# A change to a kernel

A Trainium2 kernel in raw Bass. Each change is traced through the code before it is run; then its result is given, and at the end why.

## The inputs

The reference program's inputs, by name, type and shape:

~~~text
x: float32 [2, 512, 256]
ctx_1024: float32 [2, 1024, 256]
fside_BxSxS2_0: float32 [2, 512, 1024]
mask_BxSxS2_if1: int32 [2, 512, 1024]
L0_xattn_Wq: float32 [256, 256]
L0_xattn_bq: float32 [256]
L0_xattn_Wk: float32 [256, 256]
L0_xattn_bk: float32 [256]
L0_xattn_Wv: float32 [256, 256]
L0_xattn_bv: float32 [256]
L0_xattn_Wo: float32 [256, 256]
L0_xattn_bo: float32 [256]
L0_ffn_w_router: float32 [256, 8]
L0_ffn_w_gating: float32 [256, 8]
L0_ffn_w_gate: float32 [8, 256, 1024]
L0_ffn_w_up: float32 [8, 256, 1024]
L0_ffn_w_down: float32 [8, 1024, 256]
L1_xattn_W: float32 [256, 512]
L1_xattn_b: float32 [256]
L1_ffn_router_w: float32 [256, 64]
L1_ffn_router_b: float32 [64]
L1_ffn_w1: float32 [64, 256, 64]
L1_ffn_b1: float32 [64, 64]
L1_ffn_w2: float32 [64, 64, 256]
L1_ffn_b2: float32 [64, 256]
L1_ffn_sw1: float32 [2, 256, 512]
L1_ffn_sb1: float32 [2, 512]
L1_ffn_sw2: float32 [2, 512, 256]
L1_ffn_sb2: float32 [2, 256]
L2_xattn_Wq: float32 [256, 256]
L2_xattn_bq: float32 [256]
L2_xattn_Wk: float32 [256, 256]
L2_xattn_bk: float32 [256]
L2_xattn_Wv: float32 [256, 256]
L2_xattn_bv: float32 [256]
L2_xattn_beta_risk: float32 []
L2_xattn_beta_prio: float32 []
L2_xattn_beta_impl: float32 []
L2_ffn_w12: float32 [8, 512, 256]
L2_ffn_w3: float32 [8, 256, 256]
L2_ffn_shared_w1: float32 [1024, 256]
L2_ffn_shared_w2: float32 [1024, 256]
L2_ffn_shared_w3: float32 [256, 1024]
L2_ffn_router_w: float32 [8, 256]
L2_ffn_expert_bias: float32 [8]
L3_xattn_Wg: float32 [256, 2]
L3_xattn_Wq: float32 [256, 256]
L3_xattn_Wk: float32 [256, 256]
L3_xattn_Wv: float32 [256, 256]
L3_xattn_Wo: float32 [256, 256]
L3_xattn_W1: float32 [256, 256]
L3_xattn_b1: float32 [256]
L3_xattn_W2: float32 [256, 256]
L3_xattn_b2: float32 [256]
L3_ffn_rhs: float32 [256, 256]
~~~

## The kernel

This version passes the check below. Parts that the changes do not touch are left out, as marked.

~~~python
from contextlib import ExitStack
import numpy as np
import concourse.bass as bass
from concourse import mybir
F32 = mybir.dt.float32
F32R = mybir.dt.float32r
BF16 = mybir.dt.bfloat16
ALU = mybir.AluOpType
ACT = mybir.ActivationFunctionType
X = mybir.AxisListType.X
P = 128
B, S, D = 2, 512, 256
SC = 1024
T = B * S
TC = T // P
CT = B * SC
KC = D // P
# ... lines 18 to 26 left out
E1, H1, K1 = 64, 64, 8
ES1, HS1 = 2, 512
PAIRS1 = E1 // 2
U1 = PAIRS1 + ES1 * HS1 // P
# ... lines 31 to 43 left out
def f32(ap):
    return ap.bitcast(F32)
def mm3(pe, out, lhs, rhs, start, stop):
    pe.matmul(out, lhs[0], rhs[0], start=start, stop=False, skip_group_check=True)
    pe.matmul(out, lhs[0], rhs[1], start=False, stop=False, skip_group_check=True)
    return pe.matmul(out, lhs[1], rhs[0], start=False, stop=stop, skip_group_check=True)
class Chain:
    def __init__(self, eng, sem):
        self.eng, self.sem, self.n, self.loop = eng, sem, 0, 0
    def step(self, ins):
        ins.then_inc(self.sem, 1)
        self.n += 1
    def wait(self):
        self.eng.wait_ge(self.sem, self.loop + self.n)
    def link(self, ins):
        self.step(ins)
        self.wait()
class Shared:
    pass
def allocate_shared(nc, ctx, g):
    def sb(name, shape, dt=F32):
        return ctx.enter_context(nc.sbuf_tensor(f"{name}_sb", shape, dt))
# ... lines 66 to 69 left out
    g.ident = sb("ident", [P, P])
# ... lines 71 to 77 left out
def row(g, name):
    a, b = ROWS[name]
    return g.bias_rows[:, a:b]
# ... lines 81 to 88 left out
        turned = ctx.enter_context(nc.psum_tensor("turned", [P, 2, KC * D], F32))
# ... lines 90 to 92 left out
        dve_steps = g.sem("load_dve_steps")
# ... lines 94 to 106 left out
            def _(act):
                for k in range(KC):
                    act.wait_ge(ctx_loaded[k], 16)
                    act.activation(g.ctxT_hi[:, k, :], ctxT[:, k, :], ACT.Copy).then_inc(ctx_hi_done, 1)
            @block.gpsimd
            def _(pool):
                pool.memset(g.eps[:, :], EPS)
# ... lines 114 to 151 left out
    g.xnT_hi = ctx.enter_context(nc.sbuf_tensor(f"xnT_hi_{tag}", [P, KC, T], F32R))
    g.xnT_lo = ctx.enter_context(nc.sbuf_tensor(f"xnT_lo_{tag}", [P, KC, T], F32R))
# ... lines 154 to 169 left out
    def sb(name, shape, dt=F32):
        return ctx.enter_context(nc.sbuf_tensor(f"{name}_{tag}", shape, dt))
# ... lines 172 to 174 left out
    turned_done = g.sem(f"turned_done_{tag}")
    moments_done, deviation_done = g.sem(f"moments_done_{tag}"), g.sem(f"deviation_done_{tag}")
    n = Shared()
    n.hi_done, n.lo_done = g.sem(f"norm_hi_done_{tag}"), g.sem(f"norm_lo_done_{tag}")
    def on_vector(dve):
        normalise_steps(dve, Chain(dve, own_steps), g, stats, mv, rstd, xn, moments_done, deviation_done, normal_done)
        for h in range(2):
            for k in range(KC):
                dve.wait_ge(n.hi_done, h * KC + k + 1)
                dve.tensor_tensor(g.xnT_lo[:, k, h * 512:(h + 1) * 512], turned[:, h, k, :],
                                  f32(g.xnT_hi[:, k, h * 512:(h + 1) * 512]), ALU.subtract).then_inc(n.lo_done, 1)
# ... lines 186 to 200 left out
    def wait_half(pe, h):
        pe.wait_ge(n.hi_done, KC * (h + 1))
        pe.wait_ge(n.lo_done, KC * (h + 1))
    n.on_vector, n.on_tensor, n.on_scalar, n.wait_half = on_vector, on_tensor, on_scalar, wait_half
# ... lines 205 to 207 left out
        turned = ctx.enter_context(nc.psum_tensor(f"turned_{tag}", [P, 2, KC, 4 * P], F32))
        norm = normaliser(nc, ctx, g, tag, turned)
# ... lines 210 to 213 left out
def split_weights(nc, g, ctx, tag, name, shape):
    def sb(n, dt):
        return ctx.enter_context(nc.sbuf_tensor(f"{name}_{n}_{tag}", shape, dt))
    return sb("raw", F32), sb("hi", F32R), sb("lo", F32R)
def l0_project_phase(nc, g, d):
    with ExitStack() as ctx:
        def sb(name, shape, dt=F32):
            return ctx.enter_context(nc.sbuf_tensor(name, shape, dt))
        w_raw, w_hi, w_lo = split_weights(nc, g, ctx, "p0", "wqkv0", [P, 3, KC, D])
        exact, rest = sb("kq_exact", [P, 3, 512]), sb("kq_rest", [P, 3, 512])
        parts = sb("kq_parts", [P, 3, 3, 512], BF16)
# ... lines 225 to 314 left out
def l0_attention_phase(nc, g, d):
    NR = B * GROUPS
    KT = SC // P
# ... lines 318 to 321 left out
    with ExitStack() as ctx:
        def sb(name, shape, dt=F32):
            return ctx.enter_context(nc.sbuf_tensor(name, shape, dt))
# ... lines 325 to 335 left out
        max_turned = ctx.enter_context(nc.psum_tensor("max_turned", [P, 512], F32))
# ... lines 337 to 339 left out
        exp_done = g.sem("exp_done")
# ... lines 341 to 345 left out
        dve_steps = g.sem("a0_dve_steps")
# ... lines 347 to 513 left out
    def sb(name, shape, dt=F32):
        return ctx.enter_context(nc.sbuf_tensor(name, shape, dt))
    NR = B * GROUPS
    o = g.out0 = Shared()
    o.w_raw, o.w_hi, o.w_lo = split_weights(nc, g, ctx, "o0", "wo0", [P, GROUPS, D])
# ... lines 519 to 521 left out
    o.loaded, o.split_done = g.sem("o0_loaded"), g.sem("o0_split_done")
# ... lines 523 to 529 left out
    last = r == B * GROUPS - 1
    sp.dma_start(g.out0.inverse_rows[:, r, :], g.out0.sums[:, r, :]).then_inc(g.out0.inverses_returned[last], 16)
def l0_output_phase(nc, g, d):
    NR = B * GROUPS
    o = g.out0
    with ExitStack() as ctx:
        def sb(name, shape, dt=F32):
            return ctx.enter_context(nc.sbuf_tensor(name, shape, dt))
        attn = sb("attn0", [P, 2, 512])
        attn_hi, attn_lo = sb("attn0_hi", [P, NR, 512], F32R), sb("attn0_lo", [P, NR, 512], F32R)
        inverse = ctx.enter_context(nc.psum_tensor("inverse0", [P, 4, 512], F32))
        out = ctx.enter_context(nc.psum_tensor("out0", [P, TC // 2, 2, D], F32))
        spread_done, attn_done = g.sem("spread0_done"), g.sem("attn0_done")
        hi_done, lo_done, out_done = g.sem("attn0_hi_done"), g.sem("attn0_lo_done"), g.sem("out0_done")
        with nc.Block() as block:
            @block.sync
            def _(sp):
                gather_sums(sp, g, NR - 1)
                sp.wait_ge(o.inverse_done, 2)
                return_inverses(sp, g, NR - 1)
            @block.scalar
            def _(act):
                for r in range(NR):
                    act.wait_ge(attn_done, r + 1)
                    act.activation(attn_hi[:, r, :], attn[:, r % 2, :], ACT.Copy).then_inc(hi_done, 1)
# ... lines 555 to 600 left out
def split_on_pool(pool, raw, hi, lo, loaded, split_done, load_count=16):
    pool.wait_ge(loaded, load_count)
    pool.tensor_copy(hi[:, :, :], raw[:, :, :]).then_inc(split_done, 1)
    pool.wait_ge(split_done, 1)
    pool.tensor_tensor(lo[:, :, :], raw[:, :, :], f32(hi[:, :, :]), ALU.subtract).then_inc(split_done, 1)
    pool.wait_ge(split_done, 2)
def router_logits(pe, logits, n, xT, w, k_first=True):
    for c in range(TC):
        t = slice(c * P, (c + 1) * P)
        for k in range(KC):
            last = mm3(pe, logits[:, c, 0:n], (xT[0][:, k, t], xT[1][:, k, t]),
                       (w[0][:, k, :], w[1][:, k, :]), c == 0 and k == 0, k == KC - 1)
    return last
def l0_router(nc, ctx, g, d, logits, logits_read):
    def sb(name, shape, dt=F32):
        return ctx.enter_context(nc.sbuf_tensor(name, shape, dt))
    N = 2 * E0
    w_raw, w_hi, w_lo = split_weights(nc, g, ctx, "r0", "wr0", [P, KC, N])
    top, shifted = sb("top0", [P, TC, 2]), sb("shifted0", [P, TC, 2, E0])
    exps, sums, inv = sb("exps0", [P, TC, 2, E0]), sb("sums_r0", [P, TC, 2]), sb("inv_r0", [P, TC, 2])
    both, total = sb("both0", [P, TC, E0]), sb("total0", [P, TC])
    loaded, split_done = g.sem("r0_loaded"), g.sem("r0_split_done")
    logits_done, shifted_done, exp_done = g.sem("logits0_done"), g.sem("shifted0_done"), g.sem("exp_r0_done")
    dve_steps = g.sem("r0_dve_steps")
    def on_sync(sp):
        sp.dma_start(w_raw[:, :, :], d["wr0"]).then_inc(loaded, 16)
    def on_gpsimd(pool):
        split_on_pool(pool, w_raw, w_hi, w_lo, loaded, split_done)
    def on_scalar(act):
        act.wait_ge(shifted_done, 1)
        act.activation(exps[:, :, 0, :], shifted[:, :, 0, :], ACT.Exp).then_inc(exp_done, 1)
        act.activation(exps[:, :, 1, :], shifted[:, :, 1, :], ACT.Exp, scale=10.0).then_inc(exp_done, 1)
    def on_tensor(pe):
        pe.wait_ge(split_done, 2)
        router_logits(pe, logits, N, (g.xnT_hi, g.xnT_lo), (w_hi, w_lo)).then_inc(logits_done, 1)
    def on_vector(dve):
        own = Chain(dve, dve_steps)
        dve.wait_ge(logits_done, 1)
        own.link(dve.tensor_reduce(top[:, :, :], logits[:, :, :].rearrange("p c (w e) -> p c w e", w=2), X, ALU.max))
        wide = [P, TC, E0]
# ... lines 641 to 660 left out
    r.on_sync, r.on_gpsimd, r.on_scalar, r.on_tensor, r.on_vector = on_sync, on_gpsimd, on_scalar, on_tensor, on_vector
    return r
def l2_router(nc, ctx, g, d, logits, logits_read):
    def sb(name, shape, dt=F32):
        return ctx.enter_context(nc.sbuf_tensor(name, shape, dt))
    w_raw, w_hi, w_lo = split_weights(nc, g, ctx, "r2", "wr2", [P, KC, E2])
    scores, biased = sb("scores2", [P, TC, E2]), sb("biased2", [P, TC, 2 * E2])
    largest, taken, left = sb("largest2", [P, TC, 8]), sb("taken2", [P, TC, 8]), sb("left2", [P, TC, 2 * E2])
    mask = sb("mask2", [P, TC, E2])
    loaded, split_done = g.sem("r2_loaded"), g.sem("r2_split_done")
    logits_done, scores_done, dve_steps = g.sem("logits2_done"), g.sem("scores2_done"), g.sem("r2_dve_steps")
    def on_sync(sp):
        sp.dma_start(w_raw[:, :, :], d["wr2"]).then_inc(loaded, 16)
    def on_gpsimd(pool):
        split_on_pool(pool, w_raw, w_hi, w_lo, loaded, split_done)
    def on_scalar(act):
        act.wait_ge(logits_done, 1)
        act.activation(scores[:, :, :], logits[:, :, 0:E2], ACT.Sigmoid).then_inc(scores_done, 1)
    def on_tensor(pe):
        pe.wait_ge(split_done, 2)
        router_logits(pe, logits, E2, (g.xnT_hi, g.xnT_lo), (w_hi, w_lo)).then_inc(logits_done, 1)
    def on_vector(dve):
        own = Chain(dve, dve_steps)
# ... lines 684 to 700 left out
    r.on_sync, r.on_gpsimd, r.on_scalar, r.on_tensor, r.on_vector = on_sync, on_gpsimd, on_scalar, on_tensor, on_vector
    return r
def gated_layer_phase(nc, g, d, tag, N, weights, make_router):
    FC = FU // P
    Q = 2 * FC
    with ExitStack() as ctx:
        def sb(name, shape, dt=F32):
            return ctx.enter_context(nc.sbuf_tensor(f"{name}_{tag}", shape, dt))
        def two(name, shape, dt=F32):
            return [sb(f"{name}{i}", shape, dt) for i in range(2)]
        gu_raw, gu_hi, gu_lo = two("gu_raw", [P, 2, KC, FU]), two("gu_hi", [P, 2, KC, FU], F32R), two("gu_lo", [P, 2, KC, FU], F32R)
        dn_raw, dn_hi, dn_lo = two("dn_raw", [P, FC, D]), two("dn_hi", [P, FC, D], F32R), two("dn_lo", [P, FC, D], F32R)
        h_hi, h_lo = two("h_hi", [P, FC, T], F32R), two("h_lo", [P, FC, T], F32R)
        silu, hidden = sb("silu", [P, 2, 512]), sb("hidden", [P, 2, 512])
        gate = ctx.enter_context(nc.psum_tensor(f"gate_{tag}", [P, 2, 512], F32))
        up = ctx.enter_context(nc.psum_tensor(f"up_{tag}", [P, 2, 512], F32))
        out = ctx.enter_context(nc.psum_tensor(f"out_{tag}", [P, TC // 2, 2, D], F32))
        def sem(name):
            return g.sem(f"{name}_{tag}")
        gu_loaded, dn_loaded = [sem("gu_loaded0"), sem("gu_loaded1")], [sem("dn_loaded0"), sem("dn_loaded1")]
        gu_hi_done, gu_lo_done, dn_hi_done, dn_lo_done = sem("gu_hi_done"), sem("gu_lo_done"), sem("dn_hi_done"), sem("dn_lo_done")
        gu_done, silu_done, hidden_done = sem("gu_done"), sem("silu_done"), sem("hidden_done")
        h_hi_done, h_lo_done = sem("h_hi_done"), sem("h_lo_done")
        out_done = sem("out_done")
        out_free = sem("out_free")
        norm = normaliser(nc, ctx, g, tag, out[:, :, :, :].rearrange("p (h k) j e -> p h k (j e)", h=2))
        router = make_router(nc, ctx, g, d, out[:, 0, :, :].rearrange("p j e -> p (j e)")[:, 0:TC * 16].rearrange("p (c n) -> p c n", c=TC), out_free)
# ... lines 728 to 735 left out
        with nc.Block() as block:
# ... lines 737 to 740 left out
                def load_dn(n, s):
                    sp.dma_start(dn_raw[s][:, :, :], weights[n, :, 2, :, :]).then_inc(dn_loaded[s], 16)
# ... lines 743 to 844 left out
            def _(dve):
                def period(n, s, uses, next_uses):
                    first = isinstance(n, int) and n == 0
# ... lines 848 to 853 left out
                    def low(q):
                        fc, half = divmod(q, 2)
# ... lines 856 to 867 left out
                    if not first:
                        dve.wait_ge(out_free, 4 * n)
                        for b in range(TC // 2):
                            dve.wait_ge(out_done, 4 * n + b + 1)
                            for j in range(2):
                                c = 2 * b + j
                                weight = g.cw[:, c, bass.ds(n - 1, 1)]
# ... lines 875 to 878 left out
def l1_shift_phase(nc, g, d):
    with ExitStack() as ctx:
        def sb(name, shape, dt=F32):
            return ctx.enter_context(nc.sbuf_tensor(name, shape, dt))
        w_raw, w_hi, w_lo = split_weights(nc, g, ctx, "s1", "wx1", [P, 2, KC, D])
        mean, mean_hi, mean_lo = sb("mean", [P, KC, B, P]), sb("mean_hi", [P, KC, B, P], F32R), sb("mean_lo", [P, KC, B, P], F32R)
        out = ctx.enter_context(nc.psum_tensor("out_s1", [P, TC // 2, 2, D], F32))
        loaded, hi_done, lo_done = g.sem("s1_loaded"), g.sem("s1_hi_done"), g.sem("s1_lo_done")
        mean_done, out_done, dve_steps = g.sem("mean_done"), g.sem("out_s1_done"), g.sem("s1_dve_steps")
        with nc.Block() as block:
            @block.sync
            def _(sp):
                sp.dma_start(w_raw[:, :, :, :], d["wx1"]).then_inc(loaded, 16)
            @block.scalar
            def _(act):
                act.wait_ge(mean_done, 1)
                act.activation(mean_hi[:, :, :, :], mean[:, :, :, :], ACT.Copy).then_inc(hi_done, 1)
                act.wait_ge(loaded, 16)
                act.activation(w_hi[:, :, :, :], w_raw[:, :, :, :], ACT.Copy).then_inc(hi_done, 1)
            @block.vector
            def _(dve):
                dve.tensor_scalar(mean[:, :, :, :], g.ctx_sum[:, :, :].rearrange("p k (b o) -> p k b o", o=1).to_broadcast([P, KC, B, P]),
                                  1.0 / SC, None, ALU.mult).then_inc(mean_done, 1)
                dve.wait_ge(hi_done, 1)
                dve.tensor_tensor(mean_lo[:, :, :, :], mean[:, :, :, :], f32(mean_hi[:, :, :, :]), ALU.subtract).then_inc(lo_done, 1)
                dve.wait_ge(hi_done, 2)
                dve.tensor_tensor(w_lo[:, :, :, :], w_raw[:, :, :, :], f32(w_hi[:, :, :, :]), ALU.subtract).then_inc(lo_done, 1)
# ... lines 906 to 911 left out
            def _(pe):
                pe.wait_ge(lo_done, 2)
                for m in range(TC // 2):
                    for j in range(2):
                        c = 2 * m + j
                        b, t = c * P // S, slice(c * P, (c + 1) * P)
                        for k in range(KC):
                            mm3(pe, out[:, m, j, :], (g.xnT_hi[:, k, t], g.xnT_lo[:, k, t]),
                                (w_hi[:, 0, k, :], w_lo[:, 0, k, :]), j == 0 and k == 0, False)
                        for k in range(KC):
# ... lines 922 to 1010 stand in the diff
            return ctx.enter_context(nc.sbuf_tensor(f"{name}_l1", shape, dt))
        def two(name, shape, dt=F32):
            return [sb(f"{name}{i}", shape, dt) for i in range(2)]
        up_raw, up_hi, up_lo = two("up_raw", [P, D + 1]), two("up_hi", [P, KC, P], F32R), two("up_lo", [P, KC, P], F32R)
        b1 = two("b1", [P, 1])
        dn_raw, dn_hi, dn_lo = two("dn_raw", [P, D]), two("dn_hi", [P, D], F32R), two("dn_lo", [P, D], F32R)
# ... lines 1017 to 1022 stand in the diff
        def sem(name):
            return g.sem(f"{name}_l1")
# ... lines 1025 to 1040 stand in the diff
                def load_up(n, s):
# ... lines 1042 to 1051 stand in the diff
                        load_up(2 * i + s + 2, s)
                        sp.wait_ge(dn_lo_done, 2 * i + s + 1)
                        load_dn(2 * i + s + 2, s)
            @block.tensor
            def _(pe):
                def period(n, s, uses, next_uses, pair):
                    first, has_up = isinstance(n, int) and n == 0, uses is not None
                    if has_up:
# ... lines 1060 to 1074 stand in the diff
                        pe.wait_ge(dn_lo_done, n)
                        pe.wait_ge(h_hi_done, Q * n)
                        pe.wait_ge(h_lo_done, Q * n)
# ... lines 1078 to 1091 stand in the diff
                    act.wait_ge(up_loaded[s], 16 * uses)
                    act.activation(b1[s][:, :], up_raw[s][:, D:D + 1], ACT.Copy)
                    act.activation(up_hi[s][:, :, :], up_raw[s][:, 0:D], ACT.Copy).then_inc(up_hi_done, 1)
                def period(n, s, uses, next_uses, pair):
                    if uses is None:
# ... lines 1097 to 1106 stand in the diff
                    silu_of(1)
                    act.wait_ge(down_free, n + 1)
                    high(0)
# ... lines 1110 to 1117 stand in the diff
                    pool.wait_ge(up_hi_done, n + 1)
                    pool.tensor_tensor(up_lo[s][:, :, :], up_raw[s][:, 0:D].rearrange("p (k f) -> p k f", k=KC), f32(up_hi[s][:, :, :]), ALU.subtract).then_inc(up_lo_done, 1)
                def period(n, s, uses, next_uses, pair):
                    if uses is None:
                        return
                    if not (isinstance(n, int) and n == 0):
                        pool.wait_ge(dn_lo_done, n)
                    if next_uses is not None:
                        split_up(n + 1, 1 - s)
                        pool.wait_ge(up_lo_done, n + 2)
                    if uses is not None:
# ... lines 1129 to 1152 stand in the diff
def project_phase(nc, g, d, tag, weights, bq, bk):
    with ExitStack() as ctx:
        w_raw, w_hi, w_lo = split_weights(nc, g, ctx, tag, "wqkv", [P, 3, KC, D])
        acc = ctx.enter_context(nc.psum_tensor(f"acc_{tag}", [P, 8, 512], F32))
        loaded, w_hi_done, w_lo_done = g.sem(f"w_loaded_{tag}"), g.sem(f"w_hi_done_{tag}"), g.sem(f"w_lo_done_{tag}")
        tile_done, hi_done, lo_done = g.sem(f"tile_done_{tag}"), g.sem(f"tile_hi_done_{tag}"), g.sem(f"tile_lo_done_{tag}")
# ... lines 1159 to 1168 left out
        with nc.Block() as block:
            @block.sync
            def _(sp):
                sp.dma_start(w_raw[:, :, :, :], weights).then_inc(loaded, 16)
            @block.tensor
            def _(pe):
                pe.wait_ge(w_hi_done, 1)
                pe.wait_ge(w_lo_done, 1)
                for n, (which, fc, t) in enumerate(tiles):
                    if n >= 8:
                        pe.wait_ge(lo_done, n - 7)
# ... lines 1180 to 1193 left out
            def _(act):
                act.wait_ge(loaded, 16)
                act.activation(w_hi[:, :, :, :], w_raw[:, :, :, :], ACT.Copy).then_inc(w_hi_done, 1)
                for n in range(len(tiles)):
                    hi, _, bias = place(n)
                    act.wait_ge(tile_done, n + 1)
                    if bias is None:
                        act.activation(hi, acc[:, n % 8, :], ACT.Copy).then_inc(hi_done, 1)
                    else:
                        act.activation(hi, acc[:, n % 8, :], ACT.Identity, bias=bias).then_inc(hi_done, 1)
# ... lines 1204 to 1212 left out
def attend_phase(nc, g, d, tag, phi, out_weight):
    NU = TC
    KT = SC // P
    SCALE = float(D) ** -0.5
    with ExitStack() as ctx:
        def sb(name, shape, dt=F32):
            return ctx.enter_context(nc.sbuf_tensor(f"{name}_{tag}", shape, dt))
        def two(name, shape, dt=F32):
# ... lines 1221 to 1224 left out
        neg_max, total, inverse = two("neg_max", [P, 1]), two("total", [P, 1]), two("inverse", [P, 1])
# ... lines 1226 to 1232 left out
        turned = ctx.enter_context(nc.psum_tensor(f"turned_p_{tag}", [P, KT, P], F32))
        out = ctx.enter_context(nc.psum_tensor(f"attn_out_{tag}", [P, D], F32, ))
        extra = ctx.enter_context(nc.psum_tensor(f"extra_{tag}", [P, 2, D], F32))
        def sem(name):
            return g.sem(f"{name}_{tag}")
        staged, scores_done, max_done, exp_done = sem("staged"), sem("scores_done"), sem("max_done"), sem("exp_done")
        turned_done, pT_hi_done, pT_lo_done, out_done = sem("turned_p_done"), sem("pT_hi_done"), sem("pT_lo_done"), sem("attn_out_done")
# ... lines 1240 to 1243 left out
        dve_steps = sem("attend_steps")
# ... lines 1245 to 1313 left out
                def exponentials(n, b):
                    act.wait_ge(max_done, n + 1)
                    src = biased[:, :] if phi is not None else scores[:, b, :]
                    act.activation(probs[:, :], src, ACT.Exp, bias=neg_max[b][:, :], scale=SCALE, accum_out=total[b][:, :]).then_inc(exp_done, 1)
# ... lines 1318 to 1384 left out
        def sb(name, shape, dt=F32):
            return ctx.enter_context(nc.sbuf_tensor(name, shape, dt))
        w_raw, w_hi, w_lo = split_weights(nc, g, ctx, "m3", "w12_3", [P, 2, KC, D])
        wg_raw, wg_hi, wg_lo = split_weights(nc, g, ctx, "m3", "wg3", [P, KC, 2])
        first_hi, first_lo = sb("first_hi", [P, B, KC, P], F32R), sb("first_lo", [P, B, KC, P], F32R)
        hidden = sb("hidden3", [P, KC, T])
        h_hi, h_lo = sb("h3_hi", [P, KC, T], F32R), sb("h3_lo", [P, KC, T], F32R)
# ... lines 1392 to 1396 left out
        loaded, hi_done, lo_done = g.sem("m3_loaded"), g.sem("m3_hi_done"), g.sem("m3_lo_done")
        first_done, votes_done, acc_done = g.sem("first_done"), g.sem("votes_done"), g.sem("acc3_done")
        gelu_done, h_hi_done, h_lo_done = g.sem("gelu_done"), g.sem("h3_hi_done"), g.sem("h3_lo_done")
        out_done, out_read, dve_steps = g.sem("out3_done"), g.sem("out3_read"), g.sem("m3_dve_steps")
# ... lines 1401 to 1403 left out
            def _(sp):
                sp.dma_start(w_raw[:, :, :, :], d["w12_3"]).then_inc(loaded, 16)
                sp.dma_start(wg_raw[:, :, :], d["wg3"]).then_inc(loaded, 16)
            @block.gpsimd
            def _(pool):
                own = Chain(pool, first_done)
                for b in range(B):
                    t = slice(b * S, b * S + 1)
                    own.link(pool.tensor_copy(first_hi[:, b, :, :], f32(g.xnT_hi[:, :, t]).to_broadcast([P, KC, P])))
                    own.link(pool.tensor_copy(first_lo[:, b, :, :], f32(g.xnT_lo[:, :, t]).to_broadcast([P, KC, P])))
# ... lines 1414 to 1470 left out
def int8_phase(nc, g, d, out_dram):
    with ExitStack() as ctx:
        def sb(name, shape, dt=F32):
            return ctx.enter_context(nc.sbuf_tensor(f"{name}_i8", shape, dt))
        xn = sb("xn", [P, TC, D])
        stats, mv, rstd = sb("stats", [P, TC, 6]), sb("mv", [P, TC, 2]), sb("rstd", [P, TC])
        step, inverse = sb("step", [P, TC]), sb("inverse", [P, TC])
        qT = sb("qT", [P, KC, T], BF16)
        scaled = sb("scaled", [P, TC, D])
        turned = ctx.enter_context(nc.psum_tensor("turned_i8", [P, 2, KC, 4 * P], F32))
        acc = ctx.enter_context(nc.psum_tensor("acc_i8", [P, TC // 2, 2, D], F32))
        own_steps, normal_done, rounded_done = g.sem("i8_steps"), g.sem("i8_normal_done"), g.sem("rounded_done")
        turned_done, qT_done, acc_done = g.sem("i8_turned_done"), g.sem("qT_done"), g.sem("i8_acc_done")
        x_done, stored = g.sem("x_done"), g.sem("stored")
        moments_done, deviation_done = g.sem("i8_moments_done"), g.sem("i8_deviation_done")
        with nc.Block() as block:
            @block.vector
            def _(dve):
# ... lines 1489 to 1496 left out
                for h in range(2):
                    part = xn[:, 4 * h:4 * h + 4, :]
# ... lines 1499 to 1525 left out
            def _(act):
                deviation(act, g, mv, rstd, moments_done, deviation_done)
                for h in range(2):
                    act.wait_ge(turned_done, h + 1)
                    act.activation(qT[:, :, h * 512:(h + 1) * 512], turned[:, h, :, :], ACT.Copy).then_inc(qT_done, 1)
            @block.sync
            def _(sp):
                for m in range(TC // 2):
                    sp.wait_ge(x_done, m + 1)
                    sp.dma_start(out_dram[:, 2 * m:2 * m + 2, :], g.x[:, 2 * m:2 * m + 2, :]).then_inc(stored, 16)
                sp.wait_ge(stored, 16 * (TC // 2))
def four_layers(nc, d, out_dram, upto=99):
    g = Shared()
    with ExitStack() as ctx:
        used = []
        def sem(name):
            used.append(nc.alloc_semaphore(name=name))
            return used[-1]
        g.sem = sem
# ... lines 1545 to 1561 left out
        with ExitStack() as turned:
            allocate_turned(nc, turned, g, "n1")
            g.cw = turned.enter_context(nc.sbuf_tensor("cw0", [P, TC, U0], F32))
# ... lines 1565 to 1567 left out
        with ExitStack() as turned:
            allocate_turned(nc, turned, g, "n2")
            normalise_phase(nc, g, "n2")
            l1_shift_phase(nc, g, d)
        if upto < 3:
# ... lines 1573 to 1584 stand in the diff
            g.kT_hi, g.kT_lo = [held.enter_context(nc.sbuf_tensor(f"kT_{h}_{tag}", [P, KC, CT], F32R)) for h in ("hi", "lo")]
            g.qT_hi, g.qT_lo = [held.enter_context(nc.sbuf_tensor(f"qT_{h}_{tag}", [P, KC, T], F32R)) for h in ("hi", "lo")]
            g.v_hi, g.v_lo = [held.enter_context(nc.sbuf_tensor(f"v_{h}_{tag}", [P, CT // P, D], F32R)) for h in ("hi", "lo")]
        nc.clear_and_free_semaphores(used)
        used.clear()
# ... lines 1590 to 1599 left out
        with ExitStack() as turned:
            allocate_turned(nc, turned, g, "n5")
            g.cw = turned.enter_context(nc.sbuf_tensor("cw2", [P, TC, U2], F32))
# ... lines 1603 to 1621 left out
        def _(sp):
            sp.dma_start(out_dram, g.x[:, :, :]).then_inc(stored, 16)
            sp.wait_ge(stored, 16)
def _chunked(w):
    return w.reshape(w.shape[0] // P, P, *w.shape[1:]).swapaxes(0, 1)
def _arrange(i):
# ... lines 1628 to 1656 left out
        u0 += units(i["L0_ffn_w_gate"][e], i["L0_ffn_w_up"][e], i["L0_ffn_w_down"][e])
    a["w_units0"] = np.stack(u0)
    w = i["L1_xattn_W"]
    a["wx1"] = np.stack([_chunked(w[:, :D].T), _chunked(w[:, D:].T)], axis=1)
    a["wr1"] = _chunked(i["L1_ffn_router_w"])
# ... lines 1662 to 1688 stand in the diff
    u2 = []
    for e in range(E2):
        w12 = i["L2_ffn_w12"][e]
        u2 += units(w12[:H2].T, w12[H2:].T, i["L2_ffn_w3"][e].T)
    u2 += units(i["L2_ffn_shared_w1"].T, i["L2_ffn_shared_w2"].T, i["L2_ffn_shared_w3"].T)
# ... lines 1694 to 1709 left out
~~~

## The check

Each version is built for the chip and then run in the instruction-level simulator with its race detector on. The run must end, and the outputs must be finite and agree with the reference within bounds. A version can fail by a data race, a semaphore race, a deadlock, NaN or inf, wrong values, a read of memory that it has not written, or a refusal by the build. The simulator fills memory that was never written with NaN and refuses most reads of bytes that still belong to an earlier tile.

## Change 1, to the kernel above

~~~diff
--- before.py
+++ after.py
@@ -922,89 +922,99 @@
                             last = mm3(pe, out[:, m, j, :], (mean_hi[:, k, b, :], mean_lo[:, k, b, :]),
                                        (w_hi[:, 1, k, :], w_lo[:, 1, k, :]), False, k == KC - 1)
                     last.then_inc(out_done, 1)
-def l1_router_phase(nc, g, d):
+def l1_router(nc, ctx, g, d, banks):
     HALF = E1 // 2
-    with ExitStack() as ctx:
-        def sb(name, shape, dt=F32):
-            return ctx.enter_context(nc.sbuf_tensor(name, shape, dt))
-        w_raw, w_hi, w_lo = split_weights(nc, g, ctx, "r1", "wr1", [P, KC, E1])
-        shifted, exps, left = sb("shifted1", [P, TC, E1]), sb("exps1", [P, TC, E1]), sb("left1", [P, TC, E1])
-        logit, top, largest = sb("logit1", [P, TC, E1]), sb("top1", [P, TC]), sb("largest1", [P, TC, 8])
-        total = sb("total1", [P, TC])
-        parts = sb("cw_parts", [P, TC, 2, 3, HALF], BF16)
-        ident16 = sb("ident16", [P, P], BF16)
-        logits = ctx.enter_context(nc.psum_tensor("logits1", [P, TC, E1], F32))
-        cw_turned = ctx.enter_context(nc.psum_tensor("cw_turned", [P, TC, P], F32))
-        parts_turned = ctx.enter_context(nc.psum_tensor("parts_turned", [P, 2, TC, P], BF16))
-        loaded, hi_done, lo_done = g.sem("r1_loaded"), g.sem("r1_hi_done"), g.sem("r1_lo_done")
-        logits_done, shifted_done, exp_done = g.sem("logits1_done"), g.sem("shifted1_done"), g.sem("exp_r1_done")
-        cw_done, turned_done, dve_steps = g.sem("cw1_done"), g.sem("cw1_turned_done"), g.sem("r1_dve_steps")
-        sel_loaded = g.sem("sel_loaded")
-        with nc.Block() as block:
-            @block.sync
-            def _(sp):
-                sp.dma_start(w_raw[:, :, :], d["wr1"]).then_inc(loaded, 16)
-                sp.dma_start(g.select[:, :, :], d["select"]).then_inc(sel_loaded, 16)
-                sp.wait_ge(sel_loaded, 16)
-            @block.gpsimd
-            def _(pool):
-                pool.memset(g.cwT[E1:E1 + ES1, :], 1.0)
-                pool.memset(g.cw_partsT[3 * HALF:3 * HALF + 1, :, :], 1.0)
-            @block.scalar
-            def _(act):
-                act.wait_ge(loaded, 16)
-                act.activation(w_hi[:, :, :], w_raw[:, :, :], ACT.Copy).then_inc(hi_done, 1)
-                act.wait_ge(shifted_done, 1)
-                act.activation(exps[:, :, :], shifted[:, :, :], ACT.Exp).then_inc(exp_done, 1)
-                act.wait_ge(turned_done, 1)
-                for h in range(2):
-                    act.activation(g.cw_partsT[0:3 * HALF, h, :], parts_turned[0:3 * HALF, h, :, :], ACT.Copy)
-            @block.tensor
-            def _(pe):
-                pe.wait_ge(hi_done, 1)
-                pe.wait_ge(lo_done, 1)
-                router_logits(pe, logits, E1, (g.xnT_hi, g.xnT_lo), (w_hi, w_lo)).then_inc(logits_done, 1)
-                pe.wait_ge(cw_done, 1)
-                for c in range(TC):
-                    pe.transpose(cw_turned[0:E1, c, :], exps[:, c, :], g.ident[:, :])
-                    for h in range(2):
-                        last = pe.transpose(parts_turned[0:3 * HALF, h, c, :], parts[:, c, h, :, :].rearrange("p a e -> p (a e)"), ident16[:, :])
-                last.then_inc(turned_done, 1)
-            @block.vector
-            def _(dve):
-                own = Chain(dve, dve_steps)
-                dve.wait_ge(hi_done, 1)
-                dve.tensor_tensor(w_lo[:, :, :], w_raw[:, :, :], f32(w_hi[:, :, :]), ALU.subtract).then_inc(lo_done, 1)
-                own.step(dve.tensor_copy(ident16[:, :], g.ident[:, :]))
-                dve.wait_ge(logits_done, 1)
-                own.link(dve.tensor_tensor(logit[:, :, :], logits[:, :, :], row(g, "rb1").rearrange("p (o e) -> p o e", o=1).to_broadcast([P, TC, E1]), ALU.add))
-                own.link(dve.tensor_reduce(top[:, :], logit[:, :, :], X, ALU.max))
-                wide = [P, TC, E1]
-                dve.tensor_tensor(shifted[:, :, :], logit[:, :, :], top[:, :].rearrange("p (c o) -> p c o", o=1).to_broadcast(wide), ALU.subtract).then_inc(shifted_done, 1)
-                dve.wait_ge(exp_done, 1)
-                own.link(dve.tensor_reduce(total[:, :], exps[:, :, :], X, ALU.add))
-                own.link(dve.reciprocal(total[:, :], total[:, :]))
-                own.link(dve.tensor_tensor(exps[:, :, :], exps[:, :, :], total[:, :].rearrange("p (c o) -> p c o", o=1).to_broadcast(wide), ALU.mult))
-                for c in range(TC):
-                    own.step(dve.max(largest[:, c, :], exps[:, c, :]))
-                own.wait()
-                for c in range(TC):
-                    own.step(dve.match_replace(left[:, c, :], largest[:, c, :], exps[:, c, :], 0.0))
-                own.wait()
-                own.link(dve.tensor_tensor(exps[:, :, :], exps[:, :, :], left[:, :, :], ALU.subtract))
-                own.link(dve.tensor_reduce(total[:, :], exps[:, :, :], X, ALU.add))
-                own.link(dve.reciprocal(total[:, :], total[:, :]))
-                own.link(dve.tensor_tensor(exps[:, :, :], exps[:, :, :], total[:, :].rearrange("p (c o) -> p c o", o=1).to_broadcast(wide), ALU.mult))
-                halves = exps[:, :, :].rearrange("p c (h e) -> p c h e", h=2)
-                rest = shifted[:, :, :].rearrange("p c (h e) -> p c h e", h=2)
-                own.link(dve.tensor_copy(parts[:, :, :, 0, :], halves))
-                own.link(dve.tensor_tensor(rest, halves, parts[:, :, :, 0, :], ALU.subtract))
-                own.link(dve.tensor_copy(parts[:, :, :, 1, :], rest))
-                dve.tensor_tensor(parts[:, :, :, 2, :], rest, parts[:, :, :, 1, :], ALU.subtract).then_inc(cw_done, 1)
-                dve.wait_ge(turned_done, 1)
-                dve.tensor_copy(g.cwT[0:E1, :], cw_turned[0:E1, :, :])
-def l1_units_phase(nc, g, d):
+    def sb(name, shape, dt=F32):
+        return ctx.enter_context(nc.sbuf_tensor(name, shape, dt))
+    w_raw, w_hi, w_lo = split_weights(nc, g, ctx, "r1", "wr1", [P, KC, E1])
+    shifted, exps, left = sb("shifted1", [P, TC, E1]), sb("exps1", [P, TC, E1]), sb("left1", [P, TC, E1])
+    logit, top, largest = sb("logit1", [P, TC, E1]), sb("top1", [P, TC]), sb("largest1", [P, TC, 8])
+    total = sb("total1", [P, TC])
+    parts = sb("cw_parts", [P, TC, 2, 3, HALF], BF16)
+    ident16 = sb("ident16", [P, P], BF16)
+    r = Shared()
+    r.cwT = sb("cwT", [P, T])
+    r.cw_partsT = sb("cw_partsT", [3 * HALF, 2, T], BF16)
+    logits = banks[:, 0, :].rearrange("p (c e) -> p c e", e=E1)
+    loaded, split_done, ready = g.sem("r1_loaded"), g.sem("r1_split_done"), g.sem("r1_constants_ready")
+    logits_done, shifted_done, exp_done = g.sem("logits1_done"), g.sem("shifted1_done"), g.sem("exp_r1_done")
+    parts_done, parts_turned, dve_steps = g.sem("cw_parts_done"), g.sem("cw_parts_turned"), g.sem("r1_dve_steps")
+    r.parts_copied, cw_turned, r.cw_copied = g.sem("cw_parts_copied"), g.sem("cw_turned_done"), g.sem("cw_copied")
+    own = None
+    wide = [P, TC, E1]
+    def on_sync(sp):
+        sp.dma_start(w_raw[:, :, :], d["wr1"]).then_inc(loaded, 16)
+    def on_gpsimd(pool):
+        split_on_pool(pool, w_raw, w_hi, w_lo, loaded, split_done)
+        pool.tensor_copy(ident16[:, :], g.ident[:, :]).then_inc(ready, 1)
+        pool.wait_ge(ready, 1)
+        pool.memset(r.cwT[E1:E1 + ES1, :], 1.0).then_inc(ready, 1)
+        pool.wait_ge(ready, 2)
+    def take_logits(pe):
+        pe.wait_ge(split_done, 2)
+        router_logits(pe, logits, E1, (g.xnT_hi, g.xnT_lo), (w_hi, w_lo)).then_inc(logits_done, 1)
+    def turn_parts(pe):
+        pe.wait_ge(parts_done, 1)
+        pe.wait_ge(ready, 2)
+        for h in range(2):
+            for c in range(TC):
+                last = pe.transpose(banks.bitcast(BF16)[0:3 * HALF, h, c * P:(c + 1) * P],
+                                    parts[:, c, h, :, :].rearrange("p a e -> p (a e)"), ident16[:, :])
+            last.then_inc(parts_turned, 1)
+    def turn_weights(pe):
+        for c in range(TC):
+            if c % 4 == 0:
+                pe.wait_ge(r.parts_copied, c // 4 + 1)
+            last = pe.transpose(banks[0:E1, c // 4, c % 4 * P:(c % 4 + 1) * P], exps[:, c, :], g.ident[:, :])
+        last.then_inc(cw_turned, 1)
+    def exponentials(act):
+        act.wait_ge(shifted_done, 1)
+        act.activation(exps[:, :, :], shifted[:, :, :], ACT.Exp).then_inc(exp_done, 1)
+    def copy_parts(act):
+        for h in range(2):
+            act.wait_ge(parts_turned, h + 1)
+            act.activation(r.cw_partsT[:, h, :], banks.bitcast(BF16)[0:3 * HALF, h, :], ACT.Copy).then_inc(r.parts_copied, 1)
+    def copy_weights(act):
+        act.wait_ge(cw_turned, 1)
+        act.activation(r.cwT[0:E1, :], banks[0:E1, :, :], ACT.Copy).then_inc(r.cw_copied, 1)
+    def shift_logits(dve):
+        nonlocal own
+        own = Chain(dve, dve_steps)
+        dve.wait_ge(logits_done, 1)
+        own.link(dve.tensor_tensor(logit[:, :, :], logits, row(g, "rb1").rearrange("p (o e) -> p o e", o=1).to_broadcast(wide), ALU.add))
+        own.link(dve.tensor_reduce(top[:, :], logit[:, :, :], X, ALU.max))
+        dve.tensor_tensor(shifted[:, :, :], logit[:, :, :], top[:, :].rearrange("p (c o) -> p c o", o=1).to_broadcast(wide), ALU.subtract).then_inc(shifted_done, 1)
+    def divide(dve):
+        own.link(dve.tensor_reduce(total[:, :], exps[:, :, :], X, ALU.add))
+        own.link(dve.reciprocal(total[:, :], total[:, :]))
+        own.link(dve.tensor_tensor(exps[:, :, :], exps[:, :, :], total[:, :].rearrange("p (c o) -> p c o", o=1).to_broadcast(wide), ALU.mult))
+    def find_largest(dve):
+        dve.wait_ge(exp_done, 1)
+        divide(dve)
+        for c in range(TC):
+            own.step(dve.max(largest[:, c, :], exps[:, c, :]))
+        own.wait()
+    def keep_largest(dve):
+        for c in range(TC):
+            own.step(dve.match_replace(left[:, c, :], largest[:, c, :], exps[:, c, :], 0.0))
+        own.wait()
+        own.link(dve.tensor_tensor(exps[:, :, :], exps[:, :, :], left[:, :, :], ALU.subtract))
+        divide(dve)
+    def split_parts(dve):
+        halves = exps[:, :, :].rearrange("p c (h e) -> p c h e", h=2)
+        rest = shifted[:, :, :].rearrange("p c (h e) -> p c h e", h=2)
+        own.link(dve.tensor_copy(parts[:, :, :, 0, :], halves))
+        own.link(dve.tensor_tensor(rest, halves, parts[:, :, :, 0, :], ALU.subtract))
+        own.link(dve.tensor_copy(parts[:, :, :, 1, :], rest))
+        dve.tensor_tensor(parts[:, :, :, 2, :], rest, parts[:, :, :, 1, :], ALU.subtract).then_inc(parts_done, 1)
+    r.on_sync, r.on_gpsimd = on_sync, on_gpsimd
+    r.take_logits, r.turn_parts, r.turn_weights = take_logits, turn_parts, turn_weights
+    r.exponentials, r.copy_parts, r.copy_weights = exponentials, copy_parts, copy_weights
+    r.shift_logits, r.find_largest, r.keep_largest, r.split_parts = shift_logits, find_largest, keep_largest, split_parts
+    return r
+def l1_experts_phase(nc, g, d):
     N = U1
+    NS = U1 - PAIRS1
     Q = 2
     with ExitStack() as ctx:
         def sb(name, shape, dt=F32):
@@ -1017,6 +1027,7 @@
         h_hi, h_lo = two("h_hi", [P, T], F32R), two("h_lo", [P, T], F32R)
         silu, hidden = sb("silu", [P, 2, 512]), sb("hidden", [P, 2, 512])
         b2 = sb("b2", [E1 + ES1, D])
+        select = sb("select", [3 * E1 // 2, PAIRS1 // 2, P], BF16)
         up = ctx.enter_context(nc.psum_tensor("up_l1", [P, 2, 512], F32))
         weight = ctx.enter_context(nc.psum_tensor("weight_l1", [P, 2, 512], F32))
         out = ctx.enter_context(nc.psum_tensor("out_l1", [P, TC // 2, 2, D], F32))
@@ -1025,16 +1036,25 @@
         b2_loaded = sem("b2_loaded")
         up_loaded, dn_loaded = [sem("up_loaded0"), sem("up_loaded1")], [sem("dn_loaded0"), sem("dn_loaded1")]
         up_hi_done, up_lo_done, dn_hi_done, dn_lo_done = sem("up_hi_done"), sem("up_lo_done"), sem("dn_hi_done"), sem("dn_lo_done")
-        up_done, silu_done, hidden_done = sem("up_done"), sem("silu_done"), sem("hidden_done")
+        up_done, silu_done = sem("up_done"), sem("silu_done")
+        hidden_done = sem("hidden_done")
         h_hi_done, h_lo_done = sem("h_hi_done"), sem("h_lo_done")
         down_free = sem("down_free")
-        def periods(eng, period):
-            period(0, 0, 1, 1, 0)
-            with eng.Fori(0, (N - 2) // 2) as i:
-                period(2 * i + 1, 1, i + 1, i + 2, i)
-                period(2 * i + 2, 0, i + 2, i + 2, i + 1)
-            period(N - 1, 1, N // 2, None, N // 2 - 1)
+        norm = normaliser(nc, ctx, g, "l1", out[:, :, :, :].rearrange("p (h k) j e -> p h k (j e)", h=2))
+        router = l1_router(nc, ctx, g, d, weight[:, :, :])
+        def periods(eng, period, steps):
+            for n in range(NS):
+                period(n, n % 2, n // 2 + 1, (n + 1) // 2 + 1, None)
+                if n in steps:
+                    steps[n](eng)
+            with eng.Fori(0, (N - NS) // 2 - 1) as i:
+                period(NS + 2 * i, 0, NS // 2 + i + 1, NS // 2 + i + 1, i)
+                period(NS + 2 * i + 1, 1, NS // 2 + i + 1, NS // 2 + i + 2, i)
+            period(N - 2, 0, N // 2, N // 2, PAIRS1 // 2 - 1)
+            period(N - 1, 1, N // 2, None, PAIRS1 // 2 - 1)
             period(N, 0, None, None, None)
+        def is_shared(n):
+            return isinstance(n, int) and n < NS
         with nc.Block() as block:
             @block.sync
             def _(sp):
@@ -1042,10 +1062,13 @@
                     sp.dma_start(up_raw[s][:, :], d["w1"][n, :, 0:D + 1]).then_inc(up_loaded[s], 16)
                 def load_dn(n, s):
                     sp.dma_start(dn_raw[s][:, :], d["w1"][n, :, D + 1:2 * D + 1]).then_inc(dn_loaded[s], 16)
-                for s in range(2):
-                    load_up(s, s)
-                    load_dn(s, s)
+                load_up(0, 0)
+                router.on_sync(sp)
+                load_dn(0, 0)
+                load_up(1, 1)
+                load_dn(1, 1)
                 sp.dma_start(b2[:, :], d["b2"]).then_inc(b2_loaded, 16)
+                sp.dma_start(select[:, :, :], d["select"]).then_inc(b2_loaded, 16)
                 with sp.Fori(0, (N - 2) // 2) as i:
                     for s in range(2):
                         sp.wait_ge(up_lo_done, 2 * i + s + 1)
@@ -1060,15 +1083,19 @@
                         pe.wait_ge(up_hi_done, n + 1)
                         pe.wait_ge(up_lo_done, n + 1)
                         for q in range(Q):
-                            if not first:
+                            if first:
+                                norm.wait_half(pe, q)
+                            else:
                                 pe.wait_ge(silu_done, Q * n + q - 1)
-                                pe.wait_ge(hidden_done, Q * n + q - 1)
                             t = slice(q * 512, (q + 1) * 512)
                             for k in range(KC):
-                                mm3(pe, up[:, q, :], (up_hi[s][:, k, :], up_lo[s][:, k, :]),
-                                    (g.xnT_hi[:, k, t], g.xnT_lo[:, k, t]), k == 0, k == KC - 1)
-                            pe.matmul(weight[:, q, :], g.select[0:97, bass.ds(pair, 1), :].rearrange("p o m -> p (o m)"),
-                                      g.cw_partsT[0:97, s, t], start=True, stop=True).then_inc(up_done, 1)
+                                last = mm3(pe, up[:, q, :], (up_hi[s][:, k, :], up_lo[s][:, k, :]),
+                                           (g.xnT_hi[:, k, t], g.xnT_lo[:, k, t]), k == 0, k == KC - 1)
+                            if pair is not None:
+                                pe.wait_ge(hidden_done, Q * n + q - 1)
+                                last = pe.matmul(weight[:, q, :], select[:, bass.ds(pair, 1), :].rearrange("p o m -> p (o m)"),
+                                                 router.cw_partsT[:, s, t], start=True, stop=True)
+                            last.then_inc(up_done, 1)
                     if not first:
                         o = 1 - s
                         pe.wait_ge(dn_hi_done, n)
@@ -1078,14 +1105,18 @@
                         for c in range(TC):
                             t = slice(c * P, (c + 1) * P)
                             last = mm3(pe, out[:, c // 2, c % 2, :], (h_hi[o][:, t], h_lo[o][:, t]),
-                                       (dn_hi[o][:, :], dn_lo[o][:, :]), False, not has_up)
+                                       (dn_hi[o][:, :], dn_lo[o][:, :]), isinstance(n, int) and n == 1 and c % 2 == 0, not has_up)
                         last.then_inc(down_free, 1)
+                def add_biases(pe):
+                    pe.wait_ge(b2_loaded, 32)
+                    pe.wait_ge(router.cw_copied, 1)
+                    for c in range(TC):
+                        pe.matmul(out[:, c // 2, c % 2, :], router.cwT[0:E1 + ES1, c * P:(c + 1) * P], b2[:, :],
+                                  start=False, stop=False, skip_group_check=True)
                 pe.sem_inc(down_free, 2)
-                pe.wait_ge(b2_loaded, 16)
-                for c in range(TC):
-                    pe.matmul(out[:, c // 2, c % 2, :], g.cwT[0:E1 + ES1, c * P:(c + 1) * P], b2[:, :],
-                              start=c % 2 == 0, stop=False, skip_group_check=True)
-                periods(pe, period)
+                pe.sem_inc(hidden_done, Q * NS)
+                norm.on_tensor(pe)
+                periods(pe, period, {0: router.take_logits, 5: router.turn_parts, 6: router.turn_weights, 7: add_biases})
             @block.scalar
             def _(act):
                 def split_up(n, s, uses):
@@ -1097,10 +1128,16 @@
                         return
                     def silu_of(q):
                         act.wait_ge(up_done, Q * n + q + 1)
+                        if is_shared(n) and n > 0:
+                            act.wait_ge(h_lo_done, Q * n + q - 1)
                         act.activation(silu[:, q, :], up[:, q, :], ACT.Silu, bias=b1[s][:, :]).then_inc(silu_done, 1)
                     def high(q):
-                        act.wait_ge(hidden_done, Q * n + q + 1)
-                        act.activation(h_hi[s][:, q * 512:(q + 1) * 512], hidden[:, q, :], ACT.Copy).then_inc(h_hi_done, 1)
+                        if is_shared(n):
+                            act.wait_ge(silu_done, Q * n + q + 1)
+                        else:
+                            act.wait_ge(hidden_done, Q * n + q + 1)
+                        source = silu if is_shared(n) else hidden
+                        act.activation(h_hi[s][:, q * 512:(q + 1) * 512], source[:, q, :], ACT.Copy).then_inc(h_hi_done, 1)
                     silu_of(0)
                     if next_uses is not None:
                         split_up(n + 1, 1 - s, next_uses)
@@ -1110,8 +1147,12 @@
                     high(1)
                     act.wait_ge(dn_loaded[s], 16 * uses)
                     act.activation(dn_hi[s][:, :], dn_raw[s][:, :], ACT.Copy).then_inc(dn_hi_done, 1)
+                def last_copies(act):
+                    router.copy_weights(act)
+                    act.wait_ge(h_lo_done, Q * NS)
                 split_up(0, 0, 1)
-                periods(act, period)
+                norm.on_scalar(act)
+                periods(act, period, {1: router.exponentials, 5: router.copy_parts, NS - 1: last_copies})
             @block.gpsimd
             def _(pool):
                 def split_up(n, s):
@@ -1129,24 +1170,27 @@
                         pool.wait_ge(dn_hi_done, n + 1)
                         pool.tensor_tensor(dn_lo[s][:, :], dn_raw[s][:, :], f32(dn_hi[s][:, :]), ALU.subtract).then_inc(dn_lo_done, 1)
                 split_up(0, 0)
-                periods(pool, period)
+                pool.wait_ge(up_lo_done, 1)
+                router.on_gpsimd(pool)
+                periods(pool, period, {})
             @block.vector
             def _(dve):
                 def period(n, s, uses, next_uses, pair):
-                    first = isinstance(n, int) and n == 0
                     if uses is None:
                         return
-                    for q in range(Q):
-                        dve.wait_ge(silu_done, Q * n + q + 1)
-                        if not first:
+                    source = silu if is_shared(n) else hidden
+                    if not is_shared(n):
+                        for q in range(Q):
+                            dve.wait_ge(silu_done, Q * n + q + 1)
                             dve.wait_ge(h_hi_done, Q * n + q - 1)
                             dve.wait_ge(h_lo_done, Q * n + q - 1)
-                        dve.tensor_tensor(hidden[:, q, :], silu[:, q, :], weight[:, q, :], ALU.mult).then_inc(hidden_done, 1)
+                            dve.tensor_tensor(hidden[:, q, :], silu[:, q, :], weight[:, q, :], ALU.mult).then_inc(hidden_done, 1)
                     for q in range(Q):
                         t = slice(q * 512, (q + 1) * 512)
                         dve.wait_ge(h_hi_done, Q * n + q + 1)
-                        dve.tensor_tensor(h_lo[s][:, t], hidden[:, q, :], f32(h_hi[s][:, t]), ALU.subtract).then_inc(h_lo_done, 1)
-                periods(dve, period)
+                        dve.tensor_tensor(h_lo[s][:, t], source[:, q, :], f32(h_hi[s][:, t]), ALU.subtract).then_inc(h_lo_done, 1)
+                norm.on_vector(dve)
+                periods(dve, period, {0: router.shift_logits, 2: router.find_largest, 3: router.keep_largest, 4: router.split_parts})
                 dve.wait_ge(down_free, N + 2)
                 for m in range(TC // 2):
                     dve.tensor_tensor(g.x[:, 2 * m:2 * m + 2, :], g.x[:, 2 * m:2 * m + 2, :], out[:, m, :, :], ALU.add)
@@ -1573,12 +1617,7 @@
             return store(nc, g, out_dram)
         with ExitStack() as turned:
             allocate_turned(nc, turned, g, "n3")
-            g.select = turned.enter_context(nc.sbuf_tensor("select_sb", [P, (U1 + 1) // 2, P], BF16))
-            g.cwT = turned.enter_context(nc.sbuf_tensor("cwT", [P, T], F32))
-            g.cw_partsT = turned.enter_context(nc.sbuf_tensor("cw_partsT", [P, 2, T], BF16))
-            normalise_phase(nc, g, "n3")
-            l1_router_phase(nc, g, d)
-            l1_units_phase(nc, g, d)
+            l1_experts_phase(nc, g, d)
         if upto < 4:
             return store(nc, g, out_dram)
         def allocate_kqv(held, tag):
@@ -1662,27 +1701,24 @@
     w1 = [None] * U1
     shared = [(s, f) for s in range(ES1) for f in range(0, HS1, P)]
     for n in range(U1):
-        pair, half = divmod(n, 2)
-        if n < PAIRS1:
+        if n >= len(shared):
+            pair, half = divmod(n - len(shared), 2)
             e = half * (E1 // 2) + 2 * pair
             up = np.concatenate([i["L1_ffn_w1"][e], i["L1_ffn_w1"][e + 1]], axis=1)
             down = i["L1_ffn_w2"][e:e + 2].reshape(P, D)
             b1 = i["L1_ffn_b1"][e:e + 2].reshape(P, 1)
         else:
-            s, f = shared[n - PAIRS1]
+            s, f = shared[n]
             up, down = i["L1_ffn_sw1"][s][:, f:f + P], i["L1_ffn_sw2"][s][f:f + P]
             b1 = i["L1_ffn_sb1"][s, f:f + P].reshape(P, 1)
         w1[n] = np.concatenate([_chunked(up).reshape(P, D), b1, down], axis=1)
     a["w1"] = np.stack(w1)
     a["b2"] = np.concatenate([i["L1_ffn_b2"], i["L1_ffn_sb2"]], axis=0)
-    select = np.zeros((P, (U1 + 1) // 2, P), np.float32)
-    for pair in range(U1 // 2):
-        for part in range(3):
-            if pair < PAIRS1 // 2:
-                for j in range(2):
-                    select[part * (E1 // 2) + 2 * pair + j, pair, j * H1:(j + 1) * H1] = 1.0
-        if pair >= PAIRS1 // 2:
-            select[3 * (E1 // 2), pair, :] = 1.0
+    select = np.zeros((3, E1 // 2, PAIRS1 // 2, P), np.float32)
+    for pair in range(PAIRS1 // 2):
+        for j in range(2):
+            select[:, 2 * pair + j, pair, j * H1:(j + 1) * H1] = 1.0
+    select = select.reshape(3 * E1 // 2, PAIRS1 // 2, P)
     a["select"] = select.astype(mybir.dt.np(BF16))
     a["wqkv2"] = np.stack([_chunked(i[f"L2_xattn_W{n}"].T) for n in "qkv"], axis=1)
     a["wr2"] = _chunked(i["L2_ffn_router_w"].T)
~~~

### Trace

1. Hunks in order.
 - The router phase becomes `l1_router(nc, ctx, g, d, banks)`, a set of steps. Its logits, bf16 transposes and fp32 transposes now share the two banks of `weight`. `cwT` and `cw_partsT` become router buffers, the latter with 96 partitions instead of 128. New semaphores include `ready`, `parts_done`, `parts_turned`, `parts_copied`, `cw_turned` and `cw_copied`.
 - The units phase becomes `l1_experts_phase`, with the normaliser's `turned` laid over the four `out` banks. `periods` runs the 8 shared units first.
 - Sync loads `wr1` and `select`; the latter counts on `b2_loaded`.
 - PE loses the weight matmul for shared units, moves the bias matmuls after period 7 and adds 16 to `hidden_done`.
 - Act and DVE take `silu` directly for shared units. Pool runs the router's split.
 - The host reorders `w1` and shrinks `select` to [96, 16, 128].

2. Unit counts. U1 = 32 + 8 = 40, so N = 40 and NS = 8. The static part covers n = 0..7. The loop has 32//2 - 1 = 15 trips: i = 0 gives n = 8, 9 and i = 14 gives 36, 37. The tail is 38, 39, 40. Uses for n = 8 are 5, and 16*5 equals the fifth load of slot 0; n = 9 has next 6 for unit 10; n = 38 and 39 have 20. Sync's 19 trips load units 2..39. Pairs run 0..14, then 15, inside the 16 of `select`.

3. Host order. For n ≥ 8, `divmod(n - len(shared), 2)` gives pair i and half s, since n = 8 + 2i has s = 0. `select` row part*32 + 2*pair + j picks expert 2*pair+j of half s, and `parts` is laid out as [c, h, a, e], so row a*32+e agrees. The operands are [96, 128] and [96, 512], both bf16 in SBUF. The dropped row 96 only supplied weight 1 to shared units, which now skip the multiply.

4. PSUM space and start flags. `up` 2 banks, `weight` 2, `out` 4: eight banks. Could period 1's first down matmul hit `turned` while it is read? PE's period 0 does `norm.wait_half(pe, q)` for q = 0, 1, so all 4 hi and 4 lo reads have completed. At n = 1, `c % 2 == 0` starts each bank, clearing its bits; the odd c then finds clear bits and overwrites. Biases use `start=False` after period 7 and accumulate. The old bias start is thus replaced, and the final stop is at n = 40.

5. Router life of the `weight` banks. Logits occupy 8*64 = 512 fp32 of bank 0, with one start at c = 0, k = 0. DVE reads them in `shift_logits` and links. `turn_parts` waits `parts_done`, which follows that read on DVE. `banks.bitcast(BF16)` gives 1024 bf16 per bank, so column c*128 starts at byte 256c and each run is even; this is a legal packing for the 2-byte transpose, which writes whole words. Act copies bank h after `parts_turned` ≥ h+1, while PE may write the other bank. `turn_weights` waits `parts_copied` 1 at c = 0 and 2 at c = 4. Then `copy_weights` reads both banks after `cw_turned`, and `add_biases` waits `cw_copied` before unit 8's first weight matmul. No two engines meet in one bank.

6. Who writes each operand first? `cwT` rows 0..63 come from `copy_weights`, rows 64..65 from the Pool memset, ordered by PE's `wait_ge(ready, 2)`, after which PE order carries to `add_biases`. `ident16` is behind the same wait. `cw_partsT` is complete before `parts_copied` 2. `b2` and `select` need the full 32 on `b2_loaded`, a total of two DMAs that no partial count can reach, and it is awaited before n = 8. The xnT halves reach the logits through period 0's waits.

7. The preset `sem_inc(hidden_done, Q * NS)`. Can a wait be met by the wrong increment? At n = 8, PE waits 15 and 16, both met by the preset earlier on PE. Act's first wait is 17. DVE's first increment needs `silu_done` 17, hence `up_done` 17, hence PE work after the preset. At n = 9, q = 0 the wait is 17, so exactly unit 8's half 0. At n = 39, q = 1 it is 78, unit 38's second half. Each value has one source.

8. Reuse of `silu`. Shared n > 0: Act waits `h_lo_done` 2n+q-1; for n = 1, q = 0 that is 1, the DVE read of unit 0's half 0. The Act read in `high` precedes it because DVE waited for `h_hi_done`. At n = 8 the branch is skipped; does unit 7's DVE read race? `last_copies` ends with `wait_ge(h_lo_done, 16)`, which covers both halves. From n = 9, the earlier `high` waited on `hidden_done` of unit n-1. `high` also waits `silu_done` before reading a shared unit's `silu`, so the same-engine read is fenced.

9. `h_hi` reuse: Act waits `down_free` n+1. After PE's period n the value is 2+n, so n+1 means unit n-2's down is finished. The last DVE wait of 42 is 2+40.

10. Deadlock, following the steps.
 - DVE after period 0 waits logits; PE gives them after its period 0 once Pool's split is done. Pool does that split before its period 0 and depends only on the DMA.
 - Act after period 1 waits `shifted_done`, given by DVE after period 0.
 - DVE after period 2 waits `exp_done`. PE after period 5 waits `parts_done`, given after DVE's period 4; that DVE period needs only unit 4's Act work, fed by PE period 4.
 - Act after period 5 waits for PE after period 5; PE after period 6 waits for Act after period 5, and PE's period 6 asks only `silu_done` 12 and h counts of 12 first.
 - Act after period 7 waits `cw_turned`, given after PE's period 6; PE after period 7 waits `cw_copied`. The order is acyclic.

11. DVE chain. `own` is set in `shift_logits`, called first in trace order. `rest` overwrites `shifted` only after `exp_done`. `exps` is final before `parts_done` and never written again, so PE's fp32 transposes read it safely.

12. Legality and space. Pool touches only SBUF. Act reads PSUM and writes SBUF, and the [64, 1024] against [64, 2, 512] form has the same element count. Partition starts are 0 and 64. The SBUF growth is about 8 KiB for `xn`, 8 for four router tensors, 3 for `parts` and 1.5 for weights, a small rise. The unseen lines include the normaliser's transposes and the DRAM declarations; nothing printed contradicts them.

13. Weighing: no fault found. The riskiest access is unit 8's write over `silu` while DVE may still read unit 7's, closed by `act.wait_ge(h_lo_done, Q * NS)`; next is the shared `weight` banks, closed by `parts_copied` and `cw_copied`. The residual doubts are the size-changing bitcast and the two-engine `hidden_done`. The forecast is a pass.

Verdict before the run: it passes the check (chance of passing: 83 in 100).

### Result

The version passed the check.

## Why change 1 passed

A near version failed with a data race:

~~~text
RaceCondition: Serialization hazard (Pool instruction with Q7 core 0 writing SBUF partitions 64-79 then Pool instruction with Q7 core 4 writing SBUF partitions 64-79): the earlier instruction is Pool instruction #97 and engine Pool is only synchronized with Pool instructions through #96 when the current instruction issues; two Q7 cores both reading, or both writing, the same 16 SBUF partitions at the same time can corrupt data and hang the Pool engine (seen on trn2 hardware). Make the Pool engine wait for the earlier instruction's completion before it issues the current one.
Earlier instruction:
[cut]
~~~

From that version to this one:

~~~diff
--- before.py
+++ after.py
@@ -950,4 +950,5 @@
         pool.wait_ge(ready, 1)
         pool.memset(r.cwT[E1:E1 + ES1, :], 1.0).then_inc(ready, 1)
+        pool.wait_ge(ready, 2)
     def take_logits(pe):
         pe.wait_ge(split_done, 2)
~~~

The weakest place is Pool's queue, where one short write starts at partition 64. `pool.memset(r.cwT[E1:E1 + ES1, :], 1.0)` covers partitions 64 and 65. With Q7 cores counted from the operand's start partition, core 0 serves it, in block 64-79. The next Pool compute instruction starts at partition 0, where that block belongs to core 4.

The two versions differ only in `pool.wait_ge(ready, 2)`. Without it, the message reports core 0, then core 4, writing 64-79, with Pool synchronized only through #96. The earlier instruction, #97, is likely this memset, and `pool.wait_ge(ready, 1)` had covered the copy before it. The later one is likely the `tensor_tensor` into `up_lo[1]` that period 0 reaches through `split_up(n + 1, 1 - s)`; the message text is cut. Its wait on `up_hi_done` is fed by Act and says nothing about the memset. PE's `pe.wait_ge(ready, 2)`, after its period 5, does not order these two Pool instructions.

The rule comes from the message: two Q7 cores must not both write one 16-partition block at once. The GPSIMD page of the Trainium skill adds that consecutive Pool instructions are no barrier between cores. In the old router phase a like memset was followed in its printed Pool block only by one at partition 96, in another 16-partition block.

On a chip. No chip run of this version is shown, and a pass in the simulator leaves that open.

The trace in hindsight. No step decided it on the real risk: step 6 credits `ready` 2 only to PE, and step 12 notes start 64 without asking which core writes there. Steps 4 to 9 do close the PSUM, `hidden_done` and `silu` risks.

Two false statements stand in step 10. The router split "depends only on the DMA": Pool first runs `split_up(0, 0)`, which waits `up_hi_done` 1 from Act, then `up_lo_done` 1. PE's period 6 "asks only silu_done 12 and h counts of 12": it also waits `up_hi_done` 7, `up_lo_done` 7, `dn_hi_done` 6 and `dn_lo_done` 6. Neither makes a cycle.

The pass settles the bitcast and `hidden_done` doubts for this check only. Step 12's `xn` size rests on left-out lines.

To carry over. When a change puts a Pool instruction that starts at a nonzero partition in front of one that starts at 0, check that a wait on Pool or an explicit drain of Pool covers the first one's completion; a wait on another engine alone does not order the Q7 cores.
